# A change to a kernel

A Trainium2 kernel in Tile. Each change is traced through the code before it is run; then its result is given, and at the end why.

## The inputs

The reference program's inputs, by name, type and shape:

~~~text
x: float32 [12500, 256]
src: int32 [200000]
dst: int32 [200000]
edge_weight: float32 [200000]
L0_gnn_W: float32 [2, 4, 256, 32]
L0_gnn_b: float32 [2, 4, 32]
L0_gnn_att: float32 [1, 4, 64]
L0_gnn_scale: float32 [2, 4, 32]
L0_gnn_offset: float32 [2, 4, 32]
L1_gnn_W_msg: float32 [512, 256]
L1_gnn_b_msg: float32 [256]
L1_gnn_W_upd: float32 [512, 256]
L1_gnn_b_upd: float32 [256]
L1_gnn_gamma: float32 [256]
L1_gnn_beta: float32 [256]
~~~

## The kernel

This version passes the check below. Parts that the changes do not touch are left out, as marked.

~~~python
from collections import defaultdict, deque
from contextlib import ExitStack
import concourse.bass as bass
import concourse.tile as tile
from concourse import mybir
from concourse._compat import with_exitstack
import concourse._compat as _compat
def _warn_once_fixed(msg, *args, **kwargs):
    kwargs.pop("level", None)
_compat.warn_once_per_call_stack = _warn_once_fixed
_compat.log.warn_once_per_call_stack = _warn_once_fixed
FT = mybir.dt.float32
FR = mybir.dt.float32r
BF = mybir.dt.bfloat16
I32 = mybir.dt.int32
AF = mybir.ActivationFunctionType
OP = mybir.AluOpType
AX = mybir.AxisListType
P = 128
D = 256
HD = 128
H = 4
GT = 14
# ... lines 24 to 30 stand in the diff
class Side:
    def __init__(self):
        self.due = defaultdict(deque)
        self.step = None
    def add(self, step, *pieces):
        for f in pieces:
            if f is not None:
                self.due[step].append(f)
    def begin(self, step):
        for k in sorted(k for k in self.due if k < step):
            self.run(k)
        self.step = step
    def pump(self):
        q = self.due.get(self.step)
        if q:
            q.popleft()()
    def run(self, step):
        q = self.due.pop(step, None)
        while q:
            q.popleft()()
    def end(self):
        self.run(self.step)
    def drain(self):
        for k in sorted(self.due):
            self.run(k)
@with_exitstack
def kernel_body(
    ctx: ExitStack,
    tc: tile.TileContext,
    x: bass.AP,
    src: bass.AP,
    dst: bass.AP,
    ew: bass.AP,
    w0: bass.AP,
    b0: bass.AP,
    att: bass.AP,
    sc0: bass.AP,
    of0: bass.AP,
    wm: bass.AP,
    bm: bass.AP,
# ... lines 71 to 75 left out
):
    nc = tc.nc
    N = x.shape[0]
    E = src.shape[0]
    NB = -(-N // P)
    NT = -(-E // P)
    GE = GT * P
    NG = -(-E // GE)
    ROWS = NB * P
# ... lines 85 to 89 left out
    fast.enter_context(tc.manual_schedule(engines={eng.PE, eng.Activation, eng.DVE, eng.SP}))
    sync_dep = mybir.DependencyInfo(mybir.DependencyClass.Sync, mybir.DependencyReason.DATA)
    consts = ctx.enter_context(tc.tile_pool(name="consts", bufs=1))
    dram = ctx.enter_context(tc.tile_pool(name="dram", bufs=1, space=bass.MemoryType.DRAM))
    tabs = [dram.tile([ROWS + KS * P, D], FT, name=f"tab{i}") for i in range(NTAB)]
    x1d = dram.tile([ROWS, D], FT, name="x1d")
    pd = dram.tile([ROWS, D], FT, name="pd")
    def bcast_row(ap1d, n):
        return ap1d.rearrange("(o n) -> o n", o=1).to_broadcast([P, n])
    NCH = -(-NT // P)
    srcf = consts.tile([P, NT], FT, name="srcf")
    rel = consts.tile([P, NT], FT, name="rel")
    srci = srcf.bitcast(I32)
    basei = consts.tile([1, NG], I32, name="basei")
    baseB = consts.tile([P, NG], FT, name="baseB")
    baseP = consts.tile([P, NG], FT, name="baseP")
    dcol = consts.tile([P, NG], FT, name="dcol")
    yx = consts.tile([P, NB, D], FT, name="yx")
    atts = consts.tile([P, NB, H], FT, name="atts")
    dpj = consts.tile([P, P], FT, name="dpj")
    ident = consts.tile([P, P], FT, name="ident")
    tri = consts.tile([P, KS * P], FT, name="tri")
    iotac = consts.tile([P, P], FT, name="iotac")
    pcol = consts.tile([P, 1], FT, name="pcol")
    dumpc = consts.tile([P, KS], FT, name="dumpc")
    ones = consts.tile([P, P], FT, name="ones")
    epsh = consts.tile([P, 1], FT, name="epsh")
    epsn = consts.tile([P, 1], FT, name="epsn")
# ... lines 118 to 122 left out
                   allow_small_or_imprecise_dtypes=True)
    nc.gpsimd.iota(dumpc, pattern=[[P, KS]], base=ROWS, channel_multiplier=1,
                   allow_small_or_imprecise_dtypes=True)
    nc.vector.memset(ones, 1.0)
    nc.vector.memset(epsh, EPS_H)
    nc.vector.memset(epsn, EPS_N)
    nc.vector.tensor_single_scalar(ident, dpj, 0.0, op=OP.is_equal)
    nc.vector.memset(tri, 1.0)
    nc.vector.tensor_single_scalar(tri[:, (KS - 1) * P:], dpj, 0.0, op=OP.is_ge)
    w0s = consts.tile([P, 2, 8, 32], FT, name="w0s")
    b0b = consts.tile([P, D], FT, name="b0b")
# ... lines 134 to 139 stand in the diff
            nc.scalar.dma_start(w0s[:, c], w0v[:, c])
        nc.scalar.dma_start(b0b, bcast_row(b0.rearrange("o h k -> (o h k)"), D))
        for o in range(2):
            nc.scalar.dma_start(atb[:, o], att[0:1, :, o * 32:(o + 1) * 32].to_broadcast([P, H, 32]))
        nc.scalar.dma_start(scb, bcast_row(sc0.rearrange("o h k -> (o h k)"), D))
        nc.scalar.dma_start(ofb, bcast_row(of0.rearrange("o h k -> (o h k)"), D))
    def base_reg(g):
        return nc.sync.value_load(basei[0:1, g:g + 1], min_val=0, max_val=N - P)
    with ExitStack() as l0:
        dcp = l0.enter_context(tc.tile_pool(name="dcp", bufs=1))
        meta = l0.enter_context(tc.tile_pool(name="meta", bufs=2))
        xin = l0.enter_context(tc.tile_pool(name="xin", bufs=3))
        feat = l0.enter_context(tc.tile_pool(name="feat", bufs=2))
        oh = l0.enter_context(tc.tile_pool(name="oh", bufs=2))
# ... lines 154 to 160 stand in the diff
        topc = dcp.tile([1, NG], FT, name="topc")
        nc.gpsimd.iota(topc, pattern=[[P, NG]], base=0, channel_multiplier=0,
                       allow_small_or_imprecise_dtypes=True)
        if NG > 1:
            nc.sync.dma_start(
                brow[:, 0:NG - 1],
                dst[0:(NG - 1) * GE].rearrange("(o g e) -> o g e", o=1, e=GE)[:, :, 0])
        nc.vector.memset(bf, 0.0)
        if NG > 2:
            nc.vector.tensor_scalar(bf[:, 1:NG - 1], brow[:, 1:NG - 1], float(N - P), None, op0=OP.min)
# ... lines 171 to 205 stand in the diff
            if g < NG:
                b = base_reg(g)
                xw[g] = xin.tile([P, D], FT, name="xw")
                nc.sync.dma_start(xw[g], x[bass.ds(b, P), :])
            if g < NB:
                xb[g] = xin.tile([P, D], FT, name="xb")
                n = min(P, N - g * P)
                if n < P:
                    nc.vector.memset(xb[g], 0.0)
                nc.sync.dma_start(xb[g][:n], x[g * P:g * P + n, :])
        def feat_tasks(g):
            ww, bb = g < NG, g < NB
# ... lines 218 to 224 left out
            def transposes():
                tp = ps.tile([P, 512], FT, name="tp")
                if ww:
                    for c in range(2):
                        nc.tensor.transpose(tp[:, c * P:(c + 1) * P], xw[g][:, c * P:(c + 1) * P], ident)
                if bb:
                    for c in range(2):
                        nc.tensor.transpose(tp[:, (2 + c) * P:(3 + c) * P], xb[g][:, c * P:(c + 1) * P], ident)
                xT = feat.tile([P, 4, P], FT, name="xT")
                a, z = (0 if ww else 2), (4 if bb else 2)
                nc.scalar.copy(xT[:, a:z].rearrange("p c q -> p (c q)"), tp[:, a * P:z * P])
                st["xT"] = xT
            def offsets():
                nc.vector.tensor_tensor(yx[:, g, :], xb[g], ofb, op=OP.add)
            def project():
                fp = ps.tile([P, D], FT, name="fp", bufs=1)
                for o in range(o0, o1):
                    for c in range(2):
                        nc.tensor.matmul(
                            fp[:, o * HD:(o + 1) * HD], st["xT"][:, (2 + c) if o == 0 else c, :],
# ... lines 245 to 247 left out
            def bias():
                R = feat.tile([P, 2, HD], FT, name="R")
                nc.vector.tensor_tensor(flat(R), st["fp"][:, lo:hi], b0b[:, lo:hi], op=OP.add)
                nc.scalar.activation(flat(R), flat(R), AF.Relu)
                st["R"] = R
# ... lines 253 to 266 left out
            def leaky_n():
                st["an"] = feat.tile([P, H], FT, name="an")
                a = st["a"][:, H:2 * H]
                nc.vector.scalar_tensor_tensor(st["an"], a, 0.2, a, op0=OP.mult, op1=OP.max)
            def leaky_s():
                a = st["a"][:, 0:H]
                nc.vector.scalar_tensor_tensor(atts[:, g, :], a, 0.2, a, op0=OP.mult, op1=OP.max)
            def centre():
                F = feat.tile([P, 3, HD], FT, name="F", bufs=3)
                m = st["m"][:, o0 * H:o1 * H]
                nc.vector.tensor_tensor(heads(F), heads(st["R"]),
                                        m[:, :, None].to_broadcast([P, (o1 - o0) * H, 32]), op=OP.subtract)
                st["F"] = G[g] = F
                if bb:
                    st["q"] = feat.tile([P, HD], FT, name="q", bufs=1)
                    nc.scalar.activation(st["q"], F[:, 0], AF.Square)
            def attend():
                F = st["F"]
                nc.vector.tensor_tensor(F[:, 2].rearrange("p (h k) -> p h k", h=H),
                                        F[:, 1].rearrange("p (h k) -> p h k", h=H),
                                        st["an"][:, :, None].to_broadcast([P, H, 32]), op=OP.mult)
            def var():
                v = st["v"] = feat.tile([P, H], FT, name="v")
                nc.vector.tensor_reduce(v, st["q"].rearrange("p (h k) -> p h k", h=H), AX.X, OP.add)
                nc.scalar.activation(v, v, AF.Sqrt, bias=epsh, scale=1.0 / 32)
            def rstd():
                nc.vector.reciprocal(st["v"], st["v"])
            def norm():
                c = st["F"][:, 0].rearrange("p (h k) -> p h k", h=H)
                nc.vector.tensor_tensor(c, c, st["v"][:, :, None].to_broadcast([P, H, 32]), op=OP.mult)
            def scale():
                c = st["F"][:, 0]
                nc.vector.tensor_tensor(c, c, scb[:, 0:HD], op=OP.mult)
            def put():
                nc.vector.tensor_tensor(yx[:, g, 0:HD], yx[:, g, 0:HD], st["F"][:, 0], op=OP.add)
            def add(work, s):
                w = lambda f: f if ww else None
                k = lambda f: f if bb else None
                work.add(s - 9, transposes)
                work.add(s - 7, project)
                work.add(s - 5, bias, k(offsets))
                work.add(s - 4, att_mult, mean_sum, w(lambda: rel_group(g)))
                work.add(s - 3, att_sum, mean, centre)
# ... lines 310 to 316 stand in the diff
        nc.vector.tensor_scalar(baseP, baseB, pcol, None, op0=OP.add)
# ... lines 318 to 335 stand in the diff
        for g in range(NG):
            j = k = 0
            first[g] = len(steps)
            while j < ntile[g]:
                n = min(SUP[k], ntile[g] - j)
# ... lines 341 to 346 stand in the diff
        inflight = [[] for _ in range(NTAB)]
        def widths(s):
            g, j, n = steps[s]
            return [nrows(g * GT + j + i) for i in range(n)]
        def stage_row(s):
            g, j, n = steps[s]
            e0 = (g * GT + j) * P
            w = min(n * P, E - e0)
            rp = oh.tile([P, KS * P], I32, name="rp", bufs=3)
            nc.sync.dma_start(rp[:, :w], bcast_row(src[e0:e0 + w], w))
            rps[s] = rp
        def stage_sl(s):
            g, j, n = steps[s]
            t0 = g * GT + j
            w = widths(s)
            rp = rps.pop(s)
            o = oh.tile([P, KS, P], FT, name="o")
            sl = oh.tile([P, off[KS]], FT, name="sl")
            cn = oh.tile([P, KS], FT, name="cn")
            ix = oh.tile([P, KS], I32, name="ix", bufs=4)
            for i in reversed(range(n)):
                t, r, c = t0 + i, w[i], i * P + w[i]
                m0 = (KS - 1 - i) * P
                nc.vector.tensor_scalar(o[:r, i], iotac[:r], rel[:r, t:t + 1], adjc[:r, t:t + 1],
                                        op0=OP.is_equal, op1=OP.mult)
                work.pump()
                nc.vector.scalar_tensor_tensor(sl[:r, off[i]:off[i] + c], rp[:r, :c], srcf[:r, t:t + 1],
                                               tri[:r, m0:m0 + c], op0=OP.is_equal, op1=OP.mult,
# ... lines 375 to 377 left out
            for r, a, z in parts:
                if z > a:
                    nc.vector.scalar_tensor_tensor(cn[:r, a:z], cn[:r, a:z], 1.5, dumpc[:r, a:z],
                                                   op0=OP.is_gt, op1=OP.mult)
                    work.pump()
                    nc.vector.tensor_tensor(ix[:r, a:z], cn[:r, a:z], srcf[:r, t0 + a:t0 + z], op=OP.max)
            st[s] = (o, sl, ix)
        def stage_m(s):
            g, j, n = steps[s]
            w = widths(s)
            o, sl, ix = st[s]
            mp = ps.tile([P, KS * P], FT, name="mp")
            for i in reversed(range(n)):
                r, c = w[i], i * P + w[i]
                nc.tensor.matmul(mp[:, :c], o[:r, i], sl[:r, off[i]:off[i] + c],
                                 start=(i == n - 1), stop=(i == 0))
            M = oh.tile([P, KS * P], FT, name="M")
            c = (n - 1) * P + w[-1]
            nc.scalar.copy(M[:, :c], mp[:, :c])
            st[s] = (M, ix)
        def stage_b(s):
            g, j, n = steps[s]
            w = widths(s)
            M, ix = st.pop(s)
            Gw = G[g][:, 1:3].rearrange("p o k -> p (o k)")
            tab = 0 if s < LEAD else s % NTAB
            before, now = inflight[tab], []
            for i0 in range(0, n, 2):
                m = min(2, n - i0)
                op = ps.tile([P, 2, D], FT, name="op")
# ... lines 408 to 411 left out
                if w[i0 + m - 1] == P:
                    nc.scalar.copy(ms[:, :m], op[:, :m])
                else:
                    for i in range(m):
                        nc.scalar.copy(ms[:w[i0 + i], i], op[:w[i0 + i], i])
                for i in range(m):
                    r = w[i0 + i]
                    ins = nc.gpsimd.indirect_dma_start(
                        out=tabs[tab][:, :],
                        out_offset=bass.IndirectOffsetOnAxis(ap=ix[:r, i0 + i:i0 + i + 1], axis=0),
                        in_=ms[:r, i], in_offset=None, compute_op=OP.add).ins
                    for p in now:
                        tc.declare_no_dep(ins, p, reason="the rows of a run are distinct")
                    for p in before:
                        tc.add_manual_dep(ins, p.name, sync_dep, reason="the run before it on this table")
                    now.append(ins)
# ... lines 428 to 433 stand in the diff
            feat_tasks(g)(work, s)
        for s in range(last + 1):
            if s + 2 < last:
                stage_row(s + 2)
            work.begin(s)
            if s < last:
                stage_sl(s)
                stage_m(s)
            if s >= 1:
# ... lines 443 to 465 stand in the diff
        ps = bar.enter_context(tc.tile_pool(name="ps1", bufs=3, space=bass.MemoryType.PSUM))
        nbat = -(-NB // BB)
        S = {}
        nc.vector.tensor_copy(srci, srcf)
        def bload(q):
            b = q * BB
            n = min(BB, NB - b)
            S[q] = sp.tile([P, BB, D], FT, name="S")
            for i in range(NTAB):
                v = tabs[i][b * P:(b + n) * P, :].rearrange("(b p) w -> p b w", p=P)
# ... lines 476 to 481 left out
        bs = {}
        def span(q):
            b = q * BB
            return b, min(BB, NB - b)
        def heads_a(q):
            b, n = span(q)
            A = bw.tile([P, BB, HD], FT, name="A", bufs=3)
            Q = bw.tile([P, BB, HD], FT, name="Q")
            nc.vector.tensor_tensor(A[:, :n].rearrange("p b (h k) -> p b h k", h=H),
                                    S[q][:, :n, 0:HD].rearrange("p b (h k) -> p b h k", h=H),
                                    atts[:, b:b + n, :, None].to_broadcast([P, n, H, 32]), op=OP.mult)
            nc.vector.tensor_tensor(A[:, :n], A[:, :n], S[q][:, :n, HD:D], op=OP.add)
            nc.scalar.activation(Q[:, :n], A[:, :n], AF.Square)
            bs[q] = {"A": A, "Q": Q}
        def heads_b(q):
            b, n = span(q)
            v = bw.tile([P, BB * H], FT, name="v")
            nc.vector.tensor_reduce(v[:, :n * H], bs[q]["Q"][:, :n].rearrange("p b (h k) -> p (b h) k", h=H),
                                    AX.X, OP.add)
            nc.scalar.activation(v[:, :n * H], v[:, :n * H], AF.Sqrt, bias=epsh, scale=1.0 / 32)
            bs[q]["v"] = v
        def heads_c(q):
            b, n = span(q)
            A, v = bs[q]["A"], bs[q]["v"]
            A3 = A[:, :n].rearrange("p b (h k) -> p (b h) k", h=H)
            nc.vector.reciprocal(v[:, :n * H], v[:, :n * H])
# ... lines 508 to 533 stand in the diff
            for c in range(2):
                nc.tensor.transpose(tp[:, c * P:(c + 1) * P], yx[:, b, c * P:(c + 1) * P], ident)
# ... lines 536 to 550 stand in the diff
                                  pts[q][:, :n])
        def proj(i):
            if 0 <= i < NB:
                proj_t(i)
            if 0 <= i - 2 < NB:
                proj_m(i - 2)
            if 0 <= i - 4 < NB:
# ... lines 558 to 565 stand in the diff
                heads_b(q - 1)
# ... lines 567 to 633 stand in the diff
            def total():
                aggs[g] = wk.tile([P, D], FT, name="ag")
                nc.scalar.copy(aggs[g], agg.pop(g))
            def shift():
                if g + 1 < NG:
                    se = wk.tile([P, P], FT, name="se")
                    nc.vector.tensor_scalar(se, dpj, dcol[:, g:g + 1], None, op0=OP.is_equal)
                    Q[g]["se"] = se
            def transposes():
                tp = ps.tile([P, D], FT, name="tp", bufs=1)
                for i in range(2):
                    nc.tensor.transpose(tp[:, c[i]], aggs[g][:, c[i]], ident)
                st["aT"] = wk.tile([P, D], FT, name="aT")
                nc.scalar.copy(st["aT"], tp)
            def upd(i):
                def f():
                    if i == 0:
                        st["up"] = ps.tile([P, D], FT, name="up", bufs=1)
                    a = Q[g]["xT"] if i < 2 else st["aT"]
                    nc.tensor.matmul(st["up"], a[:, c[i % 2]], wus[:, i, :], start=(i == 0), stop=(i == 3))
                return f
            def bias():
                st["h"] = wk.tile([P, D], FT, name="h")
                nc.vector.tensor_tensor(st["h"], st["up"], bub, op=OP.add)
                nc.scalar.activation(st["h"], st["h"], AF.Relu)
            def stats():
                st["bst"] = wk.tile([P, 6], FT, name="bst")
                nc.vector.bn_stats(st["bst"], st["h"])
            def aggr():
                st["mv"] = wk.tile([P, 2], FT, name="mv")
                st["rs"] = wk.tile([P, 1], FT, name="rs")
                nc.vector.bn_aggr(st["mv"], st["bst"])
                nc.scalar.activation(st["rs"], st["mv"][:, 1:2], AF.Sqrt, bias=epsn, scale=1.0)
            def recip():
                nc.vector.reciprocal(st["rs"], st["rs"])
            def apply(name):
                def f():
                    nm = wk.tile([P, 1], FT, name="nm")
                    nc.vector.scalar_tensor_tensor(nm, st["mv"][:, 0:1], -1.0, st["rs"], op0=OP.mult, op1=OP.mult)
                    y = st["h"] if name == "h" else wk.tile([P, D], FT, name=name)
                    nc.scalar.activation(y, st["h"], AF.Identity, bias=nm, scale=st["rs"])
                    st[name] = y
# ... lines 676 to 678 left out
            def store():
                nc.sync.dma_start(out[bass.ds(breg[g], P), :], st["o"])
            def add(work, s):
                work.add(s, total, shift)
                work.add(s + 1, transposes)
                for i in range(4):
                    work.add(s + 3 + i, upd(i))
                work.add(s + 7, bias)
                work.add(s + 8, stats, aggr)
                work.add(s + 9, recip, apply("h"), elem(gab, OP.mult))
                work.add(s + 10, elem(beb, OP.add))
                work.add(s + 11, elem(xw[g], OP.add))
                work.add(s + 12, stats, aggr)
                work.add(s + 13, recip, apply("o"))
                work.add(s + 14, store)
            return add
        steps = []
        first = {}
        npair = GT // 2
        for g in range(NG):
            first[g] = len(steps)
            for j in range(0, ntile[g], 2):
                steps.append((g, j, min(2, ntile[g] - j), j // 2))
        last = len(steps)
        gb = {}
        st = {}
        def gather(s):
            g, j, n, k = steps[s]
            gb[s] = gat.tile([P, 2, D], FT, name="gb")
            for i in range(n):
                t = g * GT + j + i
                r = nrows(t)
                nc.gpsimd.indirect_dma_start(
                    out=gb[s][:r, i], out_offset=None, in_=pd[:, :],
                    in_offset=bass.IndirectOffsetOnAxis(ap=srci[:r, t:t + 1], axis=0))
        def full(s):
# ... lines 715 to 727 stand in the diff
                if s % 2:
                    nc.vector.tensor_tensor(o, iotac[:, None, :].to_broadcast([P, 2, P]),
                                            rel[:, t0:t0 + 2, None].to_broadcast([P, 2, P]), op=OP.is_equal)
                else:
                    for i in range(n):
                        nc.scalar.activation(o[:, i], iotac, AF.Square, bias=rel[:, t0 + i:t0 + i + 1], scale=-1.0)
                    nc.scalar.activation(o, o, AF.Relu, bias=ones[:, 0:1], scale=-1.0)
            else:
                for i in range(n):
                    r = nrows(t0 + i)
                    nc.vector.tensor_scalar(o[:r, i], iotac[:r], rel[:r, t0 + i:t0 + i + 1], None, op0=OP.is_equal)
            qp = ps.tile([P, 2, D], FT, name="qp")
            for i in range(n):
                r = nrows(t0 + i)
                for k, q in enumerate(Q[g]["hl"]):
                    nc.tensor.matmul(qp[:r, i], oT[:, i * P:i * P + r], q, start=(k == 0), stop=(k == 1))
            work.pump()
            st[s] = (o, qp)
        def stage_b(s):
            g, j, n, k = steps[s]
            o, qp = st[s]
            z = gb[s]
            if full(s):
                nc.vector.tensor_tensor(z, qp, z, op=OP.add)
                work.pump()
                nc.scalar.activation(z, z, AF.Relu)
            else:
                for i in range(n):
                    r = nrows(g * GT + j + i)
                    nc.vector.tensor_tensor(z[:r, i], qp[:r, i], z[:r, i], op=OP.add)
                    nc.scalar.activation(z[:r, i], z[:r, i], AF.Relu)
            work.pump()
        def stage_c(s):
            g, j, n, k = steps[s]
            o, qp = st.pop(s)
            z = gb.pop(s)
            if j == 0:
                agg[g] = ps.tile([P, D], FT, name="agg")
            for i in range(n):
                r = nrows(g * GT + j + i)
                lastmm = g == 0 and j + i == ntile[g] - 1
                nc.tensor.matmul(agg[g], o[:r, i], z[:r, i], start=(j == 0 and i == 0), stop=lastmm)
            work.pump()
            if j + n == ntile[g]:
                if g > 0:
# ... lines 773 to 794 stand in the diff
                stage_b(s - 1)
                if s - 1 + GA < last:
                    gather(s - 1 + GA)
            if s >= 2:
                stage_c(s - 2)
            work.end()
        work.drain()
    flag = consts.tile([1, 1], I32, name="flag")
    with ExitStack() as fl:
        fp = fl.enter_context(tc.tile_pool(name="fl", bufs=1))
        ps = fl.enter_context(tc.tile_pool(name="psf", bufs=1, space=bass.MemoryType.PSUM))
        bad = fp.tile([P, 4], FT, name="bad")
        ext = fp.tile([P, 8], FT, name="ext")
        tail = E % P
        nf = E // P
        nc.vector.memset(ext, 0.0)
        views = [(rel[:, :nf], P, 127.0), (dcol, P, 128.0)]
        if tail:
            views.append((rel[:tail, nf:NT], tail, 127.0))
        nc.vector.memset(bad, 0.0)
        for i, (v, r, top) in enumerate(views):
# ... lines 816 to 822 left out
        pf = ps.tile([1, 1], FT, name="pf")
        nc.tensor.matmul(pf, bad[:, 3:4], ones[:, 0:1], start=True, stop=True)
# ... lines 825 to 827 left out
    with tc.If(rv > 0):
        slow_path(tc, x, src, dst, ew, out, dict(
            w0=w0s.rearrange("p c a k -> p c (a k)"), b0=b0b, att=atb.rearrange("p o h k -> p (o h k)"),
            sc=scb, of=ofb, wm=wms, bm=bmb, wu=wus, bu=bub, ga=gab, be=beb, ident=ident, tri=tri[:, (KS - 1) * P:],
            pcol=pcol, epsh=epsh, epsn=epsn))
def slow_path(tc, x, src, dst, ew, out, c):
    nc = tc.nc
    N, E = x.shape[0], src.shape[0]
    rn = max(r for r in range(1, P + 1) if N % r == 0)
    re = max(r for r in range(1, P + 1) if E % r == 0)
    with ExitStack() as ctx:
        dram = ctx.enter_context(tc.tile_pool(name="sdram", bufs=1, space=bass.MemoryType.DRAM))
        sb = ctx.enter_context(tc.tile_pool(name="ssb", bufs=1))
        ps = ctx.enter_context(tc.tile_pool(name="sps", bufs=1, space=bass.MemoryType.PSUM))
        table = lambda name, w, extra=0: dram.tile([N + extra, w], FT, name=name)
        gt, st, yt, at = table("s_g", D), table("s_sum", D, P), table("s_y", D), table("s_att", H)
        x1t, pt, qt, aggt = table("s_x1", D), table("s_p", D), table("s_q", D), table("s_agg", D, P)
        zero = sb.tile([P, D], FT, name="szero")
# ... lines 846 to 856 left out
        def transposed(t, r, name):
            tT = sb.tile([P, 2, r], FT, name=name)
            for i in range(2):
                tp = ps.tile([P, r], FT, name="stp")
                nc.tensor.transpose(tp, t[:, i * P:(i + 1) * P], c["ident"][:r, :r])
# ... lines 862 to 886 left out
        def norm(t, r, name):
            bst, mv, o = tile_(r, 6, name + "s"), tile_(r, 2, name + "a"), tile_(r, D, name)
# ... lines 889 to 916 left out
        with tc.For_i(0, N, rn) as i:
# ... lines 918 to 922 left out
            xT = transposed(xt, r, "sxT")
# ... lines 924 to 938 left out
            nc.vector.tensor_tensor(xt, xt, c["of"][:r], op=OP.add)
# ... lines 940 to 947 left out
        with tc.For_i(0, N, rn) as i:
            r, row = rn, bass.ds(i, rn)
            t, y, a = tile_(r, D, "st"), tile_(r, D, "sy"), tile_(r, H, "sat")
# ... lines 951 to 959 left out
            xT = transposed(x1, r, "sxT1")
# ... lines 961 to 964 left out
            nc.vector.tensor_tensor(q, product([(xT[:, k, :], c["wm"][:, 2 + k, :]) for k in range(2)], r, "sqp"),
                                    c["bm"][:r], op=OP.add)
# ... lines 967 to 973 left out
        with tc.For_i(0, N, rn) as i:
# ... lines 975 to 978 left out
            xT, aT = transposed(x1, r, "sxT2"), transposed(a, r, "saT")
            h = tile_(r, D, "sh")
            nc.vector.tensor_tensor(h, product([(xT[:, k, :], c["wu"][:, k, :]) for k in range(2)]
                                               + [(aT[:, k, :], c["wu"][:, 2 + k, :]) for k in range(2)], r, "su"),
                                    c["bu"][:r], op=OP.add)
            nc.scalar.activation(h, h, AF.Relu)
            y = norm(h, r, "shl")
            nc.vector.tensor_tensor(y, y, c["ga"][:r], op=OP.mult)
            nc.vector.tensor_tensor(y, y, c["be"][:r], op=OP.add)
# ... lines 988 to 992 left out
def kernel(**inputs):
# ... lines 994 to 1000 left out
    for name in _INS:
        a = _np.ascontiguousarray(inputs[name])
        arrays[f"in_{name}_dram"] = a
        args.append(nc.dram_tensor(f"in_{name}_dram", a.shape, _mybir.dt.from_np(a.dtype), kind="ExternalInput").ap())
    shape = inputs["x"].shape
    args.append(nc.dram_tensor("out_0_dram", shape, _mybir.dt.float32, kind="ExternalOutput").ap())
# ... lines 1007 to 1010 left out
~~~

## The check

Each version is built for the chip and then run in the instruction-level simulator with its race detector on. The run must end, and the outputs must be finite and agree with the reference within bounds. A version can fail by a data race, a semaphore race, a deadlock, NaN or inf, wrong values, a read of memory that it has not written, or a refusal by the build. The simulator fills memory that was never written with NaN and refuses most reads of bytes that still belong to an earlier tile. Tile gives a tile its slot at its first write; tiles of one tag take their slots in the order in which the code first writes them, while other ready work may be reordered; a deadlock over slots is found when the kernel is built.

## Change 1, to the kernel above

~~~diff
--- before.py
+++ after.py
@@ -24,7 +24,7 @@
 NTAB = 2
 SUP = (3, 3, 3, 3, 2)
 KS = max(SUP)
-LEAD = 2
+LEAD = 8
 BB = 4
 EPS_H = 1e-9
 EPS_N = 1e-5
@@ -134,6 +134,11 @@
     atb = consts.tile([P, 2, H, 32], FT, name="atb")
     scb = consts.tile([P, D], FT, name="scb")
     ofb = consts.tile([P, D], FT, name="ofb")
+    wmc = consts.tile([P, 2, D], FT, name="wmc")
+    wmr = []
+    mvs = consts.tile([P, NB, 2], FT, name="mvs")
+    rsd = consts.tile([P, NB], FT, name="rsd")
+    nmr = consts.tile([P, NB], FT, name="nmr")
     def load_l0_consts():
         w0v = w0.rearrange("o h (c p) k -> p c (o h) k", p=P)
         for c in range(2):
@@ -154,7 +159,7 @@
         msgp = l0.enter_context(tc.tile_pool(name="msgp", bufs=5))
         ps = l0.enter_context(tc.tile_pool(name="ps0", bufs=2, space=bass.MemoryType.PSUM))
         adjc = dcp.tile([P, NT], FT, name="adjc")
-        zero = dcp.tile([P, 4 * D], FT, name="zero")
+        zero = consts.tile([P, 4, D], FT, name="zero", tag="zw").rearrange("p c n -> p (c n)")
         nc.gpsimd.memset(zero, 0.0)
         brow = dcp.tile([1, NG], I32, name="brow")
         bf = dcp.tile([1, NG], FT, name="bf")
@@ -171,35 +176,37 @@
             nc.vector.tensor_tensor(bf[:, 1:NG - 1], bf[:, 1:NG - 1], topc[:, 1:NG - 1], op=OP.min)
         nc.vector.memset(bf[:, NG - 1:NG], float(N - P))
         nc.vector.tensor_copy(basei, bf)
-        def meta_chunk(c):
+        raw = {}
+        def meta_span(c):
             t0 = c * P
             nt = min(P, NT - t0)
-            full = min(nt, E // P - t0)
-            tail = E - (t0 + full) * P if full < nt else 0
-            pt = ps.tile([P, 512], FT, name="tp")
+            return t0, nt, min(nt, E // P - t0)
+        def meta_load(c):
+            t0, nt, full = meta_span(c)
+            raw[c] = []
             for i, ap in enumerate((src, dst, ew)):
                 r = meta.tile([P, P], ap.dtype, name=f"mr{i}")
-                if tail:
+                if full < nt:
                     nc.vector.memset(r[:nt], 0)
-                nc.sync.dma_start(r[:full], ap[t0 * P:(t0 + full) * P].rearrange("(r q) -> r q", q=P))
-                if tail:
-                    nc.sync.dma_start(r[full:nt, :tail],
+                if full:
+                    nc.sync.dma_start(r[:full], ap[t0 * P:(t0 + full) * P].rearrange("(r q) -> r q", q=P))
+                if full < nt:
+                    nc.sync.dma_start(r[full:nt, :E % P],
                                       ap[(t0 + full) * P:E].rearrange("(o q) -> o q", o=1))
-                if i < 2:
-                    f = meta.tile([P, P], FT, name=f"mf{i}")
-                    nc.vector.tensor_copy(f[:nt], r[:nt])
-                else:
-                    f = r
-                nc.tensor.transpose(pt[:, i * P:i * P + nt], f[:nt], ident[:nt, :nt])
-            sl = slice(t0, t0 + nt)
-            nc.vector.tensor_copy(srcf[:, sl], pt[:, 0:nt])
-            nc.vector.tensor_copy(rel[:, sl], pt[:, P:P + nt])
-            nc.vector.tensor_copy(adjc[:, sl], pt[:, 2 * P:2 * P + nt])
+                raw[c].append(r)
+        def meta_part(c, i):
+            t0, nt, full = meta_span(c)
+            f = r = raw[c][i]
+            if i < 2:
+                f = meta.tile([P, P], FT, name=f"mf{i}", bufs=1)
+                nc.vector.tensor_copy(f[:nt], r[:nt])
+            pt = ps.tile([P, 512], FT, name="tp")
+            nc.tensor.transpose(pt[:, :nt], f[:nt], ident[:nt, :nt])
+            nc.vector.tensor_copy((srcf, rel, adjc)[i][:, t0:t0 + nt], pt[:, :nt])
         def rel_group(g):
             sl = slice(g * GT, g * GT + ntile[g])
             nc.vector.tensor_scalar(rel[:, sl], rel[:, sl], baseB[:, g:g + 1], None, op0=OP.subtract)
         xw = {}
-        er = {}
         xb = {}
         G = {}
         def load_group(g):
@@ -310,7 +317,18 @@
                 work.add(s - 2, w(leaky_n), k(leaky_s), w(attend), k(var))
                 work.add(s - 1, k(rstd), k(norm), k(scale), k(put))
             return add
-        meta_chunk(0)
+        def zero_table(i, engine):
+            n = ROWS + KS * P
+            tv = tabs[i].rearrange("(p r) w -> p (r w)", p=P)
+            w = (n // P) * D
+            return [lambda k=k, z=min(4 * D, w - k): engine.dma_start(tv[:, k:k + z], zero[:, :z])
+                    for k in range(0, w, 4 * D)]
+        meta_load(0)
+        load_l0_consts()
+        for f in zero_table(0, nc.scalar):
+            f()
+        for i in range(3):
+            meta_part(0, i)
         bp = ps.tile([P, D], FT, name="fp", bufs=1)
         nc.tensor.matmul(bp[:, :NG], ones[0:1, :], bf, start=True, stop=True)
         nc.vector.tensor_copy(baseB, bp[:, :NG])
@@ -318,18 +336,6 @@
         nc.vector.memset(dcol, 0.0)
         if NG > 1:
             nc.vector.tensor_tensor(dcol[:, 0:NG - 1], baseB[:, 1:NG], baseB[:, 0:NG - 1], op=OP.subtract)
-        load_l0_consts()
-        for c in range(1, NCH):
-            meta_chunk(c)
-        def zero_table(i):
-            n = ROWS + KS * P
-            tv = tabs[i].rearrange("(p r) w -> p (r w)", p=P)
-            w = (n // P) * D
-            for k in range(0, w, 4 * D):
-                z = min(4 * D, w - k)
-                nc.sync.dma_start(tv[:, k:k + z], zero[:, :z])
-        for i in range(NTAB):
-            zero_table(i)
         work = Side()
         steps = []
         first = {}
@@ -341,6 +347,16 @@
                 steps.append((g, j, n))
                 j, k = j + n, k + 1
         last = len(steps)
+        def load_proj():
+            wmr.append(consts.tile([P, 4, D], FT, name="wms", tag="zw"))
+            nc.sync.dma_start(wmr[0], wm.rearrange("(c p) n -> p c n", p=P))
+        def centre_proj():
+            cs = ps.tile([P, 512], FT, name="tp")[:, :D]
+            for c in range(2):
+                nc.tensor.matmul(cs, ones, wmr[0][:, c, :], start=(c == 0), stop=(c == 1))
+            for c in range(2):
+                nc.vector.scalar_tensor_tensor(wmc[:, c, :], cs, -1.0 / D, wmr[0][:, c, :],
+                                               op0=OP.mult, op1=OP.add)
         off = [P * i * (i + 1) // 2 for i in range(KS + 1)]
         st = {}
         rps = {}
@@ -428,6 +444,16 @@
             inflight[tab] = now
         for s in range(min(2, last)):
             stage_row(s)
+        zeros = zero_table(1, nc.sync)
+        for k, f in enumerate(zeros):
+            work.add(k * LEAD // len(zeros), f)
+        work.add(LEAD, load_proj)
+        work.add(LEAD + 6, centre_proj)
+        for c in range(1, NCH):
+            s = max(0, c * P // 3 - 60) + 2 * c
+            work.add(s, lambda c=c: meta_load(c))
+            for i in range(3):
+                work.add(s + 4 + i, lambda c=c, i=i: meta_part(c, i))
         for g in range(max(NG, NB)):
             s = first[g] if g < NG else last + 8 + 5 * (g - NG)
             work.add(s - 14, lambda g=g: load_group(g))
@@ -443,23 +469,64 @@
                 stage_b(s - 1)
             work.end()
         work.drain()
-    rows = ctx.enter_context(tc.tile_pool(name="rows", bufs=3))
     late = ctx.enter_context(tc.tile_pool(name="late", bufs=1))
-    wms = late.tile([P, 4, D], FT, name="wms")
     wus = late.tile([P, 4, D], FT, name="wus")
     bmb = late.tile([P, D], FT, name="bmb")
     bub = late.tile([P, D], FT, name="bub")
     gab = late.tile([P, D], FT, name="gab")
     beb = late.tile([P, D], FT, name="beb")
-    nc.scalar.dma_start(wms, wm.rearrange("(c p) n -> p c n", p=P))
-    nc.scalar.dma_start(wus, wu.rearrange("(c p) n -> p c n", p=P))
-    for t, a in ((bmb, bm), (bub, bu), (gab, ga), (beb, be)):
-        nc.scalar.dma_start(t, bcast_row(a, D))
-    def load_rows(g, ap):
-        n = min(GE, E - g * GE)
-        t = rows.tile([P, GE], I32, name="erow")
-        nc.sync.dma_start(t[:, :n], bcast_row(ap[g * GE:g * GE + n], n))
-        return t
+    wms = wmr[0]
+    xin = ctx.enter_context(tc.tile_pool(name="xin1", bufs=6))
+    wk = ctx.enter_context(tc.tile_pool(name="wk", bufs=2))
+    def load_l1_consts():
+        nc.scalar.dma_start(wus, wu.rearrange("(c p) n -> p c n", p=P))
+        for t, a in ((bmb, bm), (bub, bu), (gab, ga), (beb, be)):
+            nc.scalar.dma_start(t, bcast_row(a, D))
+    def store_x1(b):
+        t = wk.tile([P, D], FT, name="x1b", bufs=3)
+        nc.scalar.activation(t, yx[:, b, :], AF.Identity, bias=nmr[:, b:b + 1], scale=rsd[:, b:b + 1])
+        nc.sync.dma_start(x1d[b * P:(b + 1) * P, :], t)
+    xw = {}
+    Q = {}
+    agg = {}
+    aggs = {}
+    breg = {}
+    def load_group(g):
+        breg[g] = base_reg(g)
+        xw[g] = xin.tile([P, D], FT, name="xw")
+        nc.sync.dma_start(xw[g], x1d[bass.ds(breg[g], P), :])
+    def prep(g, ps, b1):
+        st = {}
+        c = [slice(0, P), slice(P, D)]
+        def transposes():
+            tp = ps.tile([P, D], FT, name="tp", bufs=b1)
+            for i in range(2):
+                nc.tensor.transpose(tp[:, c[i]], xw[g][:, c[i]], ident)
+            xT = wk.tile([P, D], FT, name="xT", bufs=3)
+            nc.scalar.copy(xT, tp)
+            Q[g] = {"xT": xT}
+        def mm0():
+            st["qp"] = ps.tile([P, D], FT, name="qm", bufs=b1 + (b1 > 1))
+            nc.tensor.matmul(st["qp"], Q[g]["xT"][:, c[0]], wms[:, 2, :], start=True, stop=False)
+        def mm1():
+            nc.tensor.matmul(st["qp"], Q[g]["xT"][:, c[1]], wms[:, 3, :], start=False, stop=True)
+        def bias():
+            st["qf"] = wk.tile([P, D], FT, name="qf", bufs=1)
+            nc.vector.tensor_tensor(st["qf"], st["qp"], bmb, op=OP.add)
+        def high():
+            st["qh"] = wk.tile([P, D], FR, name="qh")
+            nc.vector.tensor_copy(st["qh"], st["qf"])
+        def low():
+            ql = wk.tile([P, D], FR, name="ql")
+            nc.vector.tensor_tensor(ql, st["qf"], st["qh"].bitcast(FT), op=OP.subtract)
+            Q[g]["hl"] = (st["qh"], ql)
+        def add(work, s):
+            work.add(s, transposes)
+            work.add(s + 1, mm0)
+            work.add(s + 2, mm1)
+            work.add(s + 3, bias)
+            work.add(s + 4, high, low)
+        return add
     with ExitStack() as bar:
         sp = bar.enter_context(tc.tile_pool(name="sp", bufs=3))
         bw = bar.enter_context(tc.tile_pool(name="bw", bufs=2))
@@ -508,26 +575,19 @@
             nc.vector.tensor_tensor(A3, A3, v[:, :n * H, None].to_broadcast([P, n * H, 32]), op=OP.mult)
             nc.gpsimd.tensor_tensor(A[:, :n], A[:, :n], scb[:, None, HD:D].to_broadcast([P, n, HD]), op=OP.mult)
             nc.gpsimd.tensor_tensor(yx[:, b:b + n, HD:D], yx[:, b:b + n, HD:D], A[:, :n], op=OP.add)
-        def norm_a(q):
+        def stats(q):
             b, n = span(q)
             bst = bw.tile([P, BB, 6], FT, name="bst")
-            mv = bw.tile([P, BB, 2], FT, name="mv")
-            rs = bw.tile([P, BB], FT, name="rs")
             for i in range(n):
                 nc.vector.bn_stats(bst[:, i], yx[:, b + i, :])
             for i in range(n):
-                nc.vector.bn_aggr(mv[:, i], bst[:, i])
-            nc.scalar.activation(rs[:, :n], mv[:, :n, 1], AF.Sqrt, bias=epsn, scale=1.0)
-            bs[q]["mv"], bs[q]["rs"] = mv, rs
-        def norm_b(q):
+                nc.vector.bn_aggr(mvs[:, b + i], bst[:, i])
+            nc.scalar.activation(rsd[:, b:b + n], mvs[:, b:b + n, 1], AF.Sqrt, bias=epsn, scale=1.0)
+        def rstd(q):
             b, n = span(q)
-            mv, rs = bs[q]["mv"], bs[q]["rs"]
-            nm = bw.tile([P, BB], FT, name="nm")
-            nc.vector.reciprocal(rs[:, :n], rs[:, :n])
-            nc.vector.scalar_tensor_tensor(nm[:, :n], mv[:, :n, 0], -1.0, rs[:, :n], op0=OP.mult, op1=OP.mult)
-            for i in range(n):
-                nc.scalar.activation(yx[:, b + i, :], yx[:, b + i, :], AF.Identity,
-                                     bias=nm[:, i:i + 1], scale=rs[:, i:i + 1])
+            nc.vector.reciprocal(rsd[:, b:b + n], rsd[:, b:b + n])
+            nc.vector.scalar_tensor_tensor(nmr[:, b:b + n], mvs[:, b:b + n, 0], -1.0, rsd[:, b:b + n],
+                                           op0=OP.mult, op1=OP.mult)
         xTs, pts, pps = {}, {}, {}
         def proj_t(b):
             tp = ps.tile([P, D], FT, name="tp")
@@ -536,15 +596,15 @@
             xTs[b] = bw.tile([P, 2, P], FT, name="xT", bufs=4)
             nc.scalar.copy(xTs[b].rearrange("p c q -> p (c q)"), tp)
         def proj_m(b):
-            pp = ps.tile([P, D], FT, name="pp")
+            pp = ps.tile([P, D], FT, name="qm", bufs=4)
             for c in range(2):
-                nc.tensor.matmul(pp, xTs[b][:, c, :], wms[:, c, :], start=(c == 0), stop=(c == 1))
+                nc.tensor.matmul(pp, xTs[b][:, c, :], wmc[:, c, :], start=(c == 0), stop=(c == 1))
             pps[b] = pp
         def proj_s(b):
             q, i = b // BB, b % BB
             if i == 0:
                 pts[q] = bw.tile([P, BB, D], FT, name="pt")
-            nc.scalar.copy(pts[q][:, i], pps.pop(b))
+            nc.scalar.activation(pts[q][:, i], pps.pop(b), AF.Copy, scale=rsd[:, b:b + 1])
             if i == BB - 1 or b == NB - 1:
                 n = i + 1
                 nc.sync.dma_start(pd[q * BB * P:(q * BB + n) * P, :].rearrange("(b p) w -> p b w", p=P),
@@ -558,8 +618,18 @@
                 proj_s(i - 4)
         for q in range(min(3, nbat)):
             bload(q)
+        load_l1_consts()
+        early = Side()
+        for b in range(min(5, NB)):
+            early.add(8 + b // 2, lambda b=b: store_x1(b))
+        for g in range(min(2, NG)):
+            early.add(13 + g, lambda g=g: load_group(g))
+            prep(g, ps, 3)(early, 15 + 5 * g)
+        if NG > 2:
+            early.add(16, lambda: load_group(2))
         ok = lambda q: 0 <= q < nbat
         for q in range(nbat + 5):
+            early.begin(q)
             if ok(q):
                 heads_a(q)
             if ok(q - 1):
@@ -567,67 +637,22 @@
             pieces = list(range((q - 4) * BB, (q - 3) * BB)) if q < nbat + 4 else list(range(nbat * BB, NB + 4))
             for i in pieces[:2]:
                 proj(i)
-            if ok(q - 2):
-                norm_a(q - 2)
+            if ok(q - 3):
+                stats(q - 3)
             if ok(q - 1):
                 heads_c(q - 1)
-            if ok(q - 2):
-                norm_b(q - 2)
+            if ok(q - 3):
+                rstd(q - 3)
             for i in pieces[2:]:
                 proj(i)
             if ok(q + 3):
                 bload(q + 3)
+            early.end()
+        early.drain()
     with ExitStack() as l1:
-        xin = l1.enter_context(tc.tile_pool(name="xin1", bufs=4))
         gat = l1.enter_context(tc.tile_pool(name="gat", bufs=7))
         oh = l1.enter_context(tc.tile_pool(name="oh1", bufs=3))
-        wk = l1.enter_context(tc.tile_pool(name="wk", bufs=2))
         ps = l1.enter_context(tc.tile_pool(name="ps2", bufs=2, space=bass.MemoryType.PSUM))
-        def store_x1(b):
-            nc.sync.dma_start(x1d[b * P:(b + 1) * P, :], yx[:, b, :])
-        xw = {}
-        er = {}
-        Q = {}
-        agg = {}
-        aggs = {}
-        breg = {}
-        def load_group(g):
-            breg[g] = base_reg(g)
-            xw[g] = xin.tile([P, D], FT, name="xw")
-            nc.sync.dma_start(xw[g], x1d[bass.ds(breg[g], P), :])
-            er[g] = load_rows(g, dst)
-        def prep(g):
-            st = {}
-            c = [slice(0, P), slice(P, D)]
-            def transposes():
-                tp = ps.tile([P, D], FT, name="tp", bufs=1)
-                for i in range(2):
-                    nc.tensor.transpose(tp[:, c[i]], xw[g][:, c[i]], ident)
-                xT = wk.tile([P, D], FT, name="xT", bufs=3)
-                nc.scalar.copy(xT, tp)
-                Q[g] = {"xT": xT}
-            def mm0():
-                st["qp"] = ps.tile([P, D], FT, name="qm", bufs=1)
-                nc.tensor.matmul(st["qp"], Q[g]["xT"][:, c[0]], wms[:, 2, :], start=True, stop=False)
-            def mm1():
-                nc.tensor.matmul(st["qp"], Q[g]["xT"][:, c[1]], wms[:, 3, :], start=False, stop=True)
-            def bias():
-                st["qf"] = wk.tile([P, D], FT, name="qf", bufs=1)
-                nc.vector.tensor_tensor(st["qf"], st["qp"], bmb, op=OP.add)
-            def high():
-                st["qh"] = wk.tile([P, D], FR, name="qh")
-                nc.vector.tensor_copy(st["qh"], st["qf"])
-            def low():
-                ql = wk.tile([P, D], FR, name="ql")
-                nc.vector.tensor_tensor(ql, st["qf"], st["qh"].bitcast(FT), op=OP.subtract)
-                Q[g]["hl"] = (st["qh"], ql)
-            def add(work, s):
-                work.add(s, transposes)
-                work.add(s + 1, mm0)
-                work.add(s + 2, mm1)
-                work.add(s + 3, bias)
-                work.add(s + 4, high, low)
-            return add
         def finish(g):
             st = {}
             c = [slice(0, P), slice(P, D)]
@@ -715,13 +740,20 @@
             g, j, n, k = steps[s]
             return n == 2 and nrows(g * GT + j + 1) == P
         work = Side()
+        drow = {}
+        def stage_row(s):
+            g, j, n, k = steps[s]
+            e0 = (g * GT + j) * P
+            w = min(n * P, E - e0)
+            drow[s] = oh.tile([P, 2 * P], I32, name="dr", bufs=4)
+            nc.sync.dma_start(drow[s][:, :w], bcast_row(dst[e0:e0 + w], w))
         def stage_a(s):
             g, j, n, k = steps[s]
             t0 = g * GT + j
             nr = sum(nrows(t0 + i) for i in range(n))
             oT = oh.tile([P, 2 * P], FR, name="oT")
             o = oh.tile([P, 2, P], FT, name="o")
-            nc.vector.tensor_scalar(oT[:, :nr], er[g][:, j * P:j * P + nr], baseP[:, g:g + 1], None,
+            nc.vector.tensor_scalar(oT[:, :nr], drow.pop(s)[:, :nr], baseP[:, g:g + 1], None,
                                     op0=OP.is_equal)
             work.pump()
             if full(s):
@@ -773,22 +805,20 @@
                     nc.tensor.matmul(agg[g], Q[g - 1]["se"], aggs[g - 1], start=False, stop=True)
                 finish(g)(work, s + 2)
                 if g + 2 < NG:
-                    prep(g + 2)(work, s + 2)
+                    prep(g + 2, ps, 1)(work, s + 2)
                 if g + 3 < NG:
                     load_group(g + 3)
                 if g + 5 < NB:
-                    store_x1(g + 5)
-        for b in range(min(5, NB)):
-            store_x1(b)
-        for g in range(min(3, NG)):
-            load_group(g)
-        for g in range(min(2, NG)):
-            prep(g)(work, 5 * g - 10)
+                    work.add(s + 4, lambda: store_x1(g + 5))
         GA = 4
         for s in range(min(GA, last)):
             gather(s)
+        for s in range(min(3, last)):
+            stage_row(s)
         for s in range(last + 2):
             work.begin(s)
+            if s + 3 < last:
+                stage_row(s + 3)
             if s < last:
                 stage_a(s)
             if 1 <= s <= last:
~~~

### Trace

1. The hunks, in order.
- `LEAD` goes from 2 to 8. New `consts` tiles are `wmc`, `mvs`, `rsd` and `nmr`.
- `zero` moves from `dcp` to `consts` under tag "zw"; `wms` later takes the same tag.
- `meta_chunk` splits into `meta_load` and `meta_part` (tags mr0-2, mf0-1 with bufs=1, PSUM tag tp). Chunks from 1 on become side work.
- Table 0 is zeroed from the ACT queue at once; table 1 from SP as side work.
- `load_proj` and `centre_proj` fill `wms` and `wmc`.
- The `rows` pool goes. `xin1` (6 bufs), `wk` and `prep` move ahead of the `bar` block.
- `norm_a`/`norm_b` become `stats`/`rstd`, and yx stays unnormalised. `proj_m` uses `wmc`; `proj_s` scales by `rsd`. PSUM tag pp becomes "qm", bufs=4.
- `early` runs `store_x1`, `load_group` and `prep` inside `bar`.
- The last phase stages dst per step in tag "dr", bufs=4, and defers `store_x1(g + 5)`.

2. Tag "zw" has one slot. Can `wms` overwrite zeros still being read? Table 1's pieces sit at `k * LEAD // len(zeros)`, which runs 0..7, and `load_proj` sits at 8. `begin`, `end` and `drain` all run lower keys first, so every reader of `zero` is issued before `wms` is first written. Tile releases the old tile after all its accessors, the ACT-queue DMAs included, and those wait on nothing later. Both tiles have shape [P, 4, D].

3. Table 1 against the accumulates: `tab = 0 if s < LEAD else s % NTAB`. Steps 0..7 use table 0; step 8 again uses 0, and step 9 is the first on table 1. Its zeroing is issued by step 7, and `tabs[1]` is a tile, so the write-after-write wait is generated. `declare_no_dep` names only `now`, never a zeroing DMA. Table 0 stays chained through `inflight[0]`: step 8 takes step 7's list as `before`. The Trainium skill's DMA page says an accumulate loses a write that lands in between and that the earlier semaphore must be waited for; `add_manual_dep(... sync_dep ...)` keeps that wait.

4. Metadata timing. Five steps cover 14 tiles. Chunk 1 starts at tile 128, which is group 9 (126..139), first step 45; `rel_group(9)` is at 41. Chunk 1 loads at max(0, 42-60)+2 = 2, with parts at 6, 7, 8. Chunk 2: tile 256 is in group 18, first step 90, `rel_group` at 86; load at 25+4 = 29, parts by 35. Chunk 3 loads at 68+6 = 74 against about step 135. The lead holds as c grows (44.7c against 45.7c). With full = 0 the DMA is skipped, and the tail row follows the memset. `mr` has two slots per tag and a chunk's loads precede its parts by four steps, so mf at one slot only serialises.

5. `centre_proj` runs at 14, six steps after `load_proj`. `ones` is [128,128], so `cs` holds the column sum over 256 rows on every partition, and `wmc` = W - colsum/256. Then rsd·(y@wmc) = rsd·(y@W - mean·colsum), which is the normalised product the old code formed. The STT has one PSUM input, `cs`, which the vector engine may read.

6. Order in `bar`. For batch k, `heads_c` is at q = k+1, `stats` and `rstd` at k+3, `proj_t` at k+4, and `proj_s` at k+5 (i-4 is one batch back). So `rsd` is written two trips before `pts` reads it. In the last trip, q = nbat+4, pieces run from nbat·4 to NB+3, so `proj_s(NB-1)` happens. `store_x1` for blocks 0..4 runs at 8..10; batch 1's `rstd` is at 4. A short loop falls to `early.drain()`, in key order. `activation(..., AF.Copy, scale=rsd[...])` takes a [P,1] pointer scale, which the ScalarE page lists as an operand form.

7. Can "qm" deadlock? `prep` writes it at the end of trip s+1 and `bias` frees it at the end of s+3; eight `proj_m` tiles are written between. PE order is manual, and `mm1` comes after four of them. In `proj(i)`, block i-2 is written while i-3 and i-4 are unread, so three slots are enough for the projection and `prep` holds one: four, and `bufs=b1 + (b1 > 1)` is 4. Under fixed rotation the fourth tile would need the held slot and PE would block before `mm1`. Slots come from a free pool, though, so the slot of i-5, already read by an earlier `proj_s`, is taken. The two preps (16..18 and 21..23) never overlap. Banks: tp 3 + qm 4 = 7 of 8.

8. `prep` tiles `qh` and `ql` have two slots, for groups 0 and 1; group 2's come after group 0 ends. All `ps1` tiles are finished by `early.drain()` inside the block. In `ps2`, qm gets 1 + 0 = 1 slot, as before.

9. Does the deferral at `work.add(s + 4, ...)` put a block after its reader? `stage_c` gets s-2, so it lands two loop steps later. Windows start at no more than g·128 (`topc`), so an interior `load_group(g+3)` needs blocks through g+3. Block g+4 was queued when group g-1 ended, seven steps earlier, and is already issued. The last window starts at N-P, and the set of blocks issued by its load equals that of the old order. The lambda's `g` is local to each call.

10. `dr`: at step s tiles s..s+3 are live, four slots; `stage_row(s + 3)` reuses step s-1's, already read by `stage_a`. Width `w` equals the sum of `nrows`, so `[:, :nr]` is all written. The first three come from the prologue.

11. Space: `rows` gave back 3 × 7168 = 21504 bytes. `xin1` takes 6 KiB, and `wk` now also lives beside `sp` and `bw`. The `wk` tags printed are mostly 1 to 3 KiB each, about 25 KiB in all. The total is not formed here.

12. Names: the L0 closures over `xin`, `xw`, `load_group` and `ps` have all been drained before those names are rebound. `wmr[0]` exists because `load_proj` has run at step 8 of the L0 loop.

13. No fault is established. The riskiest new access is `prep`'s held "qm" slot among the `proj_m` tiles, closed by `bufs=b1 + (b1 > 1)` with free-slot allocation; a build deadlock or a space refusal is the remaining risk. The forecast is a pass.

Verdict before the run: it passes the check (chance of passing: 78 in 100).

### Result

The version passed the check.

## Why change 1 passed

A near version deadlocked:

~~~text
DeadlockException: Deadlock detected!
Tile xw_28317 (needed by I-28318, InstDMACopy from kernel.py::499) is waiting for a slot of tag 'xw' (without tag= or offset=, a tile's tag is its name) of pool 'xin1' (bufs=4); all of that tag's slots are held by xw_26916, xw_26992, xw_27140, xw_28110.
Tile gb_28504 (needed by I-28507, InstDMACopy from kernel.py::738) is waiting for a slot of tag 'gb' (without tag= or offset=, a tile's tag is its name) of pool 'gat' (bufs=7); all of that tag's slots are held by gb_28273, gb_28298, gb_28356, gb_28385, gb_28417, gb_28445, gb_28476.
If the tiles on a line above must be live at the same time, raise bufs= for their tag or give some of them another tag.
[cut]
~~~

From that version to this one:

~~~diff
--- before.py
+++ after.py
@@ -208,5 +208,4 @@
             nc.vector.tensor_scalar(rel[:, sl], rel[:, sl], baseB[:, g:g + 1], None, op0=OP.subtract)
         xw = {}
-        er = {}
         xb = {}
         G = {}
@@ -478,5 +477,5 @@
     beb = late.tile([P, D], FT, name="beb")
     wms = wmr[0]
-    xin = ctx.enter_context(tc.tile_pool(name="xin1", bufs=4))
+    xin = ctx.enter_context(tc.tile_pool(name="xin1", bufs=6))
     wk = ctx.enter_context(tc.tile_pool(name="wk", bufs=2))
     def load_l1_consts():
@@ -489,5 +488,4 @@
         nc.sync.dma_start(x1d[b * P:(b + 1) * P, :], t)
     xw = {}
-    er = {}
     Q = {}
     agg = {}
~~~

The easiest place to break was tag `xw` of pool `xin1`, whose tiles live longer than a group. `finish(g)` starts at loop trip L and its last read, `elem(xw[g], OP.add)`, is queued at L+11. A full group of 14 tiles takes 7 steps, so at L+7 `load_group(g + 4)` is issued while `xw` of g to g+3 is still live. That makes five tiles. `bufs=6` covers them.

The near version had `bufs=4`; the two deleted `er = {}` lines are inert. Its message shows an `xw` copy waiting on four held slots. The likely cycle is this: SP, whose order is fixed by `manual_schedule`, stops at that load. The row for trip L+11 is issued by `stage_row(s + 3)` at L+8, behind the load. So the vector engine stops in `stage_a` of L+11, before the add that frees the slot (the body of `elem` is left out; the add is taken to be on the vector engine). The full `gb` tag probably follows from the same stall.

The old kernel also had four slots and five live tiles. It was protected because `load_group` fetched the whole dst row in `er[g]` groups ahead, so no per-step row queued behind the load. The slot rule comes from Tile and the message; the lifetimes come from the code.

On a chip. No chip run of this version is shown, and a pass in the simulator leaves that open.

The trace in hindsight. The forecast was right, but no step counted `xw` lifetimes, the count that decides the near version. Step 10 checked the `dr` slots without asking what stands ahead of those loads on SP, and step 11 took `xin1` only as space. Step 13 calls the "qm" slot the riskiest access; the demonstrated risk was `xw`, closed by `bufs=6`.

Step 11's "about 25 KiB in all" is high: the printed `wk` tags come to about 20 KiB, with `elem` left out.

The pass settles the step 7 doubt on "qm" as a build deadlock and the step 11 doubt on space. Steps 2 to 6, 8 to 10 and 12 recount correctly; step 11 left the total unformed.

To carry over. When per-step loads move onto a queue that also carries a load waiting for a pool slot, count that tag's live tiles through its last deferred reader. Then check whether that reader needs a load queued behind the waiting one.
